# Three attention layers and a top-1 expert feed-forward in raw Bass

A Trainium2 kernel in raw Bass, and a series of changes to it. Each change is traced through the code, then its result is given.

The kernel runs 48 attention blocks, 16 sequences in each of a self, a cross and an FFN layer, and then routes every row to one of 8 experts. The tensor, scalar and vector engines walk the same loop `for b in range(LAST_SLOT)` and do their parts of several blocks per slot, so that scores, exponentials, output sums and projections of neighbouring blocks overlap. Scores live in three pairs of PSUM banks that `pair_turns()` hands round between maxima and exponentials, while the banks `work` and `small` serve the transposes and projections. On the tensor engine `claim` waits for the semaphore count that the bank's previous holder left in `let_go`. Other ordering between engines is by counted semaphores, most of them one per kind of step.

## The inputs

The reference program's inputs, by name, type and shape:

~~~text
x: float32 [16, 128, 128]
ctx_1024: float32 [16, 128, 128]
fside_Bx16xSxS2_0: float32 [16, 16, 128, 128]
L0_xattn_Wq: float32 [128, 128]
L0_xattn_bq: float32 [128]
L0_xattn_Wk: float32 [128, 128]
L0_xattn_bk: float32 [128]
L0_xattn_Wv: float32 [128, 128]
L0_xattn_bv: float32 [128]
L0_xattn_Wo: float32 [128, 128]
L0_xattn_bo: float32 [128]
L0_ffn_ln1_g: float32 [128]
L0_ffn_ln1_b: float32 [128]
L0_ffn_ln2_g: float32 [128]
L0_ffn_ln2_b: float32 [128]
L0_ffn_wq: float32 [128, 128]
L0_ffn_bq: float32 [128]
L0_ffn_wk: float32 [128, 128]
L0_ffn_bk: float32 [128]
L0_ffn_wv: float32 [128, 128]
L0_ffn_bv: float32 [128]
L0_ffn_wo: float32 [128, 128]
L0_ffn_bo: float32 [128]
L0_ffn_gate_w: float32 [128, 8]
L0_ffn_gate_b: float32 [8]
L0_ffn_w1: float32 [8, 128, 512]
L0_ffn_b1: float32 [8, 512]
L0_ffn_w2: float32 [8, 512, 128]
L0_ffn_b2: float32 [8, 128]
~~~

## The kernel

This version passes the check below. Parts that the changes do not touch are left out, as marked.

~~~python
import numpy as np
from contextlib import ExitStack
import concourse.bass as bass
from concourse import mybir
B, S, D = 16, 128, 128
NH, HD = 16, 8
E, F = 8, 512
FC = F // 128
EPS = 1e-5
SCALE = HD ** -0.5
G = 4
NG = NH // G
PAIR = 2 * S
VS = 16
MASKED = -1e30
NB = 3 * B
NP = NB // 2
FIRST_CROSS, FIRST_FFN = B, 2 * B
CROSS_PAIR, FFN_PAIR = B // 2, B
NRING, NBIAS, NVAUG, NBIASED = 4, 5, 8, 3
TILE = 128
NTILES = B * S // TILE + E - 1
TBUF = 4
WIDTH = 2 * D + 1
SELF, CROSS, FFN = 0, 1, 2
FIRST_STEP, LAST_STEP = 0, 1
BIAS_AT = {4: 16, 6: 17, 8: 18, 10: 19, 12: 20}
LAST_NORMS = {42: 0, 43: 1, 44: 2, 45: 3, 46: 4, 47: 5, 49: 6, 51: 7}
LAST_SLOT = 52
def layer(b):
    return b // B
def player(q):
    return 2 * q // B
def projected_first(b):
    c = b - 4 if b <= 35 else b - 3
    return c if FIRST_CROSS <= c < NB else None
def projected_second(b):
    return 32 if b == 35 else None
def pair_turns():
    turns = []
    for b in range(NB):
        if FIRST_CROSS <= b + 2 < NB:
            turns += [("max", b + 2, 0), ("max", b + 2, 1)]
        turns += [("exp", b, 0), ("exp", b, 1)]
    return {turn: n % 3 for n, turn in enumerate(turns)}
PAIR_BANKS = pair_turns()
def wait(eng, sem, value):
    if value > 0:
        eng.wait_ge(sem, value)
def build(nc, a, out):
    f32, bf16, i32 = mybir.dt.float32, mybir.dt.bfloat16, mybir.dt.int32
    ALU, ACT, AX = mybir.AluOpType, mybir.ActivationFunctionType, mybir.AxisListType
    ctx = ExitStack()
    with ctx:
        def sb(name, shape, dt=f32):
            return ctx.enter_context(nc.sbuf_tensor(name, shape, dt))
        def sem(name):
            return ctx.enter_context(nc.semaphore(name))
        def bank(name):
            return ctx.enter_context(nc.psum_tensor(name, [128, 512], f32))
# ... lines 61 to 134 left out
        pair_banks = ctx.enter_context(nc.psum_tensor("pair_banks", [128, 6, 512], f32))
# ... lines 136 to 140 left out
        att_scratch = nc.dram_tensor("att_scratch", (2, NH, S, HD), f32, kind="Internal").ap()
        routed = nc.dram_tensor("routed_rows", (NTILES * TILE, WIDTH), f32, kind="Internal").ap()
# ... lines 143 to 167 left out
        s_vp = sem("v_products")
        s_vself = sem("self_v_ready")
        s_v = sem("v_ready")
        s_mp = sem("max_products")
        s_mfree = sem("max_bank_read")
        s_rmax = sem("row_maxes")
        s_sub = sem("maxes_subtracted")
        s_mhi = sem("max_high_part")
        s_mparts = sem("max_parts")
        s_mtr = sem("max_transposed")
        s_maxT = sem("maxT_ready")
        s_e = sem("scores_ready")
        s_p = sem("probs_ready")
        s_pv = sem("outputs_added")
        s_out = sem("out_copied")
        s_otr = sem("out_transposed")
        s_inv = sem("rowsum_inverted")
        s_att = sem("attention_ready")
        s_attw = [sem(f"attention_written{i}") for i in range(2)]
        s_attr = [sem(f"attention_rows_loaded{i}") for i in range(2)]
        s_atr = sem("attention_transposed")
        s_attT = sem("attT_ready")
        s_oproj = sem("out_projected")
        s_res = sem("residual_done")
        s_g = sem("gate_products")
# ... lines 193 to 213 left out
        WEIGHTS = 15 * 16
        MOE_LOADS = (2 * E + 2) * 16
        block = ctx.enter_context(nc.Block())
        def tile_range(s, ahead):
            return 0 <= s + ahead < NTILES
        def norm_pair(q):
            return q - NP if q >= NP else None
        def prep_bank(q):
            return small if q == 1 else work
        def pair(kind, b, half):
            p = PAIR_BANKS[kind, b, half]
            return pair_banks[:, 2 * p:2 * p + 2, :]
        def bank_of(kind, b, g):
            return pair_banks[:, 2 * PAIR_BANKS[kind, b, g // 2] + g % 2, :]
        def pair_done(eng, q):
            if q < 0:
                return
            if player(q) == CROSS:
                eng.wait_ge(s_mp, 4 * (q - CROSS_PAIR) + 4)
            else:
                eng.wait_ge(s_e, 4 * q + 4)
        @block.sync
        def _(sp):
            xr = a["x"].rearrange("b s d -> s b d")
            def load_ctx(q):
                i, n = q % 2, 2 * q - B
                if q - 2 >= CROSS_PAIR:
                    sp.wait_ge(s_t, q - 1)
                sp.dma_start(ctx_in[:, i, :, :], a["ctx"][n:n + 2].rearrange("b s d -> s b d")).then_inc(s_ctx[i], 16)
            def load_expert(b):
                e = (b - FIRST_FFN - 1) // 2
                if b == FIRST_FFN + 1:
                    sp.wait_ge(s_mfree, 2 * B)
                if b % 2 == 1:
                    sp.dma_start(w1[:, e, :], a["w1"][e]).then_inc(s_moe, 16)
                else:
                    sp.dma_start(w2[:, e, :, :], a["w2"][e].rearrange("(c p) h -> p c h", p=128)).then_inc(s_moe, 16)
            def write_attention(c):
                sp.wait_ge(s_att, c + 1)
                if c - 2 >= FIRST_CROSS:
                    sp.wait_ge(s_attr[c % 2], 16 * ((c - 2 - B) // 2 + 1))
                sp.dma_start(att_scratch[c % 2].rearrange("h t d -> t h d"),
                             att[:, c % 2, :].rearrange("p (h d) -> p h d", d=HD)).then_inc(s_attw[c % 2], 16)
            def read_attention(c):
                sp.wait_ge(s_attw[c % 2], 16 * ((c - B) // 2 + 1))
                if c - 2 >= FIRST_CROSS:
                    sp.wait_ge(s_atr, c - 2 - B + 1)
                sp.dma_start(att_rows[:, c % 2, :],
                             att_scratch[c % 2].rearrange("h (a r) d -> (h a) (r d)", a=HD)).then_inc(s_attr[c % 2], 16)
            def write_filler(t):
                tiles = slice(t * 8, min(t * 8 + 8, NTILES))
                n = tiles.stop - tiles.start
                sp.wait_ge(s_pool_const, 8)
                sp.dma_start(routed.rearrange("(t p) w -> p t w", p=TILE)[:, tiles, :],
                             filler[:].unsqueeze(1).to_broadcast([128, n, WIDTH])).then_inc(s_fill, 16)
            weights = [(wx[k][:], a["w_" + k]) for k in wx]
            weights.append((cols[:], a["cols"]))
            weights += [(rows[:, i, :], a[k].partition_broadcast(128)) for i, k in enumerate(("xbv", "xbo", "fbv", "fbo"))]
            weights += [(gate_w[:, 0:E], a["gate_w"]), (gate_b[:], a["gate_b"].partition_broadcast(128))]
            def load_weights(first, last):
                for dst, src in weights[first:last]:
                    sp.dma_start(dst, src).then_inc(s_w, 16)
# ... lines 276 to 294 left out
            def load_values(i):
                wait(sp, s_xT, i + 1 - TBUF)
                sp.dma_start(tile_xn[:, i % TBUF, :],
                             routed[i * TILE:(i + 1) * TILE, 0:D]).then_inc(s_values[i % TBUF], 16)
            def load_residuals(i):
                wait(sp, s_stored[i % TBUF], i // TBUF * 16)
                sp.dma_start(tile_res[:, i % TBUF, :],
                             routed[i * TILE:(i + 1) * TILE, D:WIDTH]).then_inc(s_residuals[i % TBUF], 16)
# ... lines 303 to 310 left out
        def _(pool):
# ... lines 312 to 329 left out
            def mask_lanes(dst, src):
                return nc.gpsimd.tensor_tensor(dst, src.unsqueeze(1).to_broadcast([128, G, PAIR]),
                                               in_lane[:].unsqueeze(2).to_broadcast([128, G, PAIR]), ALU.mult)
            def self_queries(q):
                i = q % NRING
                pool.wait_ge(s_selfT, q + 1)
                pair_done(pool, q - NRING)
                mask_lanes(q_lane[:, i, :, :], kT[:, i, :]).then_inc(s_qlane, 1)
            def masked_keys(q):
                i = q % NRING
                pool.wait_ge(s_qkT, q - CROSS_PAIR + 1)
                pair_done(pool, q - NRING)
                mask_lanes(k_lane[:, i, :, :], kT[:, i, :]).then_inc(s_klane, 1)
            def masked_queries(q):
                i = q % NRING
                mask_lanes(q_lane[:, i, :, :], qT[:, i, :]).then_inc(s_qlane, 1)
            def subtract_maxes(b, half):
                i, u, two = b % NBIASED, 2 * (b - B) + half, slice(2 * half, 2 * half + 2)
                pool.wait_ge(s_rmax, u + 1)
                v = biased[:, i, two, :].rearrange("p g (h k) -> p (g h) k", k=S)
                nc.gpsimd.tensor_tensor(v, v, rowmax[:, b % 2, 8 * half:8 * half + 8].unsqueeze(2).to_broadcast([128, 8, S]),
                                        ALU.subtract).then_inc(s_sub, 1)
# ... lines 352 to 361 left out
            def self_values(q):
                pool.wait_ge(s_xn, q + 1)
                wait(pool, s_pv, 2 * q - 6)
                for s in range(2):
                    last = nc.gpsimd.tensor_copy(vaug[:, (2 * q + s) % NVAUG, :, 0:3:2, 0:HD],
                                                 xn[:, q % 2, s, :].rearrange("p (h i d) -> p h i d", i=2, d=HD))
                last.then_inc(s_vself, 1)
            def cross_residuals(q):
                pool.wait_ge(s_xn, q + 1)
                for n in (2 * q - B, 2 * q - B + 1):
                    last = nc.gpsimd.tensor_tensor(x_sb[:, n, :], x_sb[:, n, :], rows[:, 1, :], ALU.add)
                last.then_inc(s_resbias, 1)
# ... lines 374 to 385 left out
            def rows_sum(j):
                two = slice(2 * j, 2 * j + 2)
                nc.gpsimd.tensor_tensor(rows_out[:, two, D:2 * D], x_sb[:, two, :], y_sb[:, two, :],
                                        ALU.add).then_inc(s_rr, 1)
# ... lines 390 to 397 left out
            nc.gpsimd.affine_select(out=in_head[:], in_=in_head[:], compare_op=ALU.is_ge, fill=0.0, base=0,
                                    pattern=[[-HD, G], [-G * HD, NG]], channel_multiplier=1).then_inc(s_lane, 1)
            pool.wait_ge(s_lane, 2)
            nc.gpsimd.affine_select(out=in_head[:], in_=in_head[:], compare_op=ALU.is_ge, fill=0.0, base=HD - 1,
                                    pattern=[[HD, G], [G * HD, NG]], channel_multiplier=-1).then_inc(s_lane, 1)
            inverse_deviation(0)
            nc.gpsimd.affine_select(out=causal[:], in_=causal[:], compare_op=ALU.is_ge, fill=MASKED, base=0,
                                    pattern=[[0, G], [1, S]], channel_multiplier=-1).then_inc(s_ident, 1)
            inverse_deviation(1)
            pool.wait_ge(s_lane, 4)
# ... lines 408 to 464 left out
            pool.wait_ge(s_fill, 3 * 16)
            pool.wait_ge(s_rr, NP - FFN_PAIR)
            pool.wait_ge(s_pool_const, 9)
            pool.wait_ge(s_xn, NP + 8)
            pool.wait_ge(s_route, 1)
            for n in range(B):
                nc.gpsimd.indirect_dma_start(
                    out=routed, out_offset=bass.IndirectOffsetOnAxis(ap=position_i[:, n:n + 1], axis=0),
                    in_=rows_out[:, n, :], in_offset=None).then_inc(s_routed, 16)
            for i in range(NTILES):
                buf = i % TBUF
                pool.wait_ge(s_sum, i + 1)
                nc.gpsimd.indirect_dma_start(
                    out=out.rearrange("b s d -> (b s) d"),
                    out_offset=bass.IndirectOffsetOnAxis(ap=tile_res[:, buf, :].bitcast(i32)[:, D:D + 1], axis=0),
                    in_=tile_res[:, buf, 0:D], in_offset=None,
                    bounds_check=B * S - 1, oob_is_err=False).then_inc(s_stored[buf], 16)
        @block.tensor
        def _(pe):
            def mm(o, lhsT, rhs, start=True, stop=True, **kw):
                return nc.tensor.matmul(o, lhsT, rhs, start=start, stop=stop, **kw)
            def tr(o, src, stop=True):
                return nc.tensor.matmul(o, src, ident[:], start=True, stop=stop, is_transpose=True)
            let_go = {}
            def claim(bank):
                if bank in let_go:
                    pe.wait_ge(*let_go[bank])
            def transposes(q):
                bk = prep_bank(q)
                claim("small" if q == 1 else "work")
                pe.wait_ge(s_xn, q + 1)
                for s in range(2):
                    last = tr(bk[:, s * S:(s + 1) * S], xn[:, q % 2, s, :])
                if player(q) == CROSS:
                    pe.wait_ge(s_ctx[q % 2], 16 * ((q - CROSS_PAIR) // 2 + 1))
                    for s in range(2):
                        last = tr(bk[:, PAIR + s * S:PAIR + (s + 1) * S], ctx_in[:, q % 2, s, :])
                last.then_inc(s_t, 1)
                if player(q) == SELF:
                    let_go["small" if q == 1 else "work"] = s_selfT, q + 1
                else:
                    let_go["work"] = s_hT, q - CROSS_PAIR + 1
            def qk_products(q):
                cross = player(q) == CROSS
                wq, wk = ("xq", "xk") if cross else ("fq", "fk")
                claim("work")
                pe.wait_ge(s_hT, q - CROSS_PAIR + 1)
                pe.wait_ge(s_wq, 2)
                mm(work[:, 0:PAIR], wx[wq][:], hT[:, 0, :])
                mm(work[:, PAIR:2 * PAIR], wx[wk][:], hT[:, 1 if cross else 0, :]).then_inc(s_qkp, 1)
                let_go["work"] = s_qkT, q - CROSS_PAIR + 1
            def v_products(q):
                cross = player(q) == CROSS
                claim("small")
                for s in range(2):
                    last = mm(small[:, s * S:(s + 1) * S], hT[:, 1 if cross else 0, s * S:(s + 1) * S],
                              wx["xv" if cross else "fv"][:])
                last.then_inc(s_vp, 1)
                let_go["small"] = s_v, q - CROSS_PAIR + 1
            def last_transposes(j):
                claim("work")
                pe.wait_ge(s_xn, NP + j + 1)
                for s in range(2):
                    last = tr(work[:, s * S:(s + 1) * S], rows_out[:, 2 * j + s, 0:D])
                last.then_inc(s_t, 1)
                let_go["work"] = s_hn2, j + 1
            def gate(j):
                claim("work")
                pe.wait_ge(s_hn2, j + 1)
                for s in range(2):
                    last = mm(work[:, s * S:(s + 1) * S], hn2T[:, j % 2, s * S:(s + 1) * S], gate_w[:])
                last.then_inc(s_g, 1)
                let_go["work"] = s_logits, j + 1
            def row_products(kind, b, still, moving, start):
                i, s = b // 2 % NRING, b % 2
                done = []
                for g in range(NG):
                    rows_of = slice(G * HD * g, G * HD * (g + 1))
                    done.append(mm(bank_of(kind, b, g).rearrange("p (h k) -> p h k", h=G),
                                   still[rows_of, i, s * S:(s + 1) * S], moving[rows_of, i, :, s * S:(s + 1) * S],
                                   start=start, stop=kind == "max" or layer(b) == SELF, tile_position=(G * HD * g, 0)))
                return done
            def self_scores(b):
                for g in range(NG):
                    if g % 2 == 0:
                        claim(PAIR_BANKS["exp", b, g // 2])
                    mm(bank_of("exp", b, g), identb[:], causal[:].rearrange("p g k -> p (g k)"), stop=False)
                pe.wait_ge(s_qlane, b // 2 + 1)
                done = row_products("exp", b, kT, q_lane, start=False)
                for half in range(2):
                    done[2 * half + 1].then_inc(s_e, 1)
                    let_go[PAIR_BANKS["exp", b, half]] = s_p, 2 * b + half + 1
            def cross_scores(b, half):
                claim(PAIR_BANKS["exp", b, half])
                pe.wait_ge(s_sub, 2 * (b - B) + half + 1)
                for g in (2 * half, 2 * half + 1):
                    for h in range(G):
                        last = tr(bank_of("exp", b, g)[:, h * S:(h + 1) * S],
                                  biased[:, b % NBIASED, g, h * S:(h + 1) * S])
                last.then_inc(s_e, 1)
                let_go[PAIR_BANKS["exp", b, half]] = s_p, 2 * b + half + 1
            def ffn_scores(b):
                for half in range(2):
                    claim(PAIR_BANKS["exp", b, half])
                pe.wait_ge(s_qlane, CROSS_PAIR + b // 2 - FFN_PAIR + 1)
                row_products("exp", b, kT, q_lane, start=True)
            def less_maxes(b):
                pe.wait_ge(s_maxT, b - FIRST_FFN + 1)
                for h in range(G):
                    for g in range(NG):
                        rows_of = slice(G * HD * g, G * HD * (g + 1))
                        last = mm(bank_of("exp", b, g)[:, h * S:(h + 1) * S], pick[rows_of, h, :],
                                  maxT[rows_of, b % 2, :], start=False, stop=h == G - 1, tile_position=(G * HD * g, 0))
                        if h == G - 1 and g % 2 == 1:
                            last.then_inc(s_e, 1)
                for half in range(2):
                    let_go[PAIR_BANKS["exp", b, half]] = s_p, 2 * b + half + 1
            def score_maxes(b):
                for half in range(2):
                    claim(PAIR_BANKS["max", b, half])
                pe.wait_ge(s_klane, b // 2 - CROSS_PAIR + 1)
                done = row_products("max", b, qT, k_lane, start=True)
                for half in range(2):
                    done[2 * half + 1].then_inc(s_mp, 1)
                    let_go[PAIR_BANKS["max", b, half]] = s_mfree, 2 * (b - B) + half + 1
            def max_transposed(b):
                claim("small")
                pe.wait_ge(s_mparts, b - FIRST_FFN + 1)
                nc.tensor.transpose(small[:].bitcast(bf16)[:, 0:128], maxparts[:], identb[:]).then_inc(s_mtr, 1)
                let_go["small"] = s_maxT, b - FIRST_FFN + 1
            def add_outputs(b):
# ... lines 596 to 599 left out
                else:
                    pe.wait_ge(s_v, b // 2 - CROSS_PAIR + 1)
                for two in range(2):
                    for i in range(2):
# ... lines 604 to 611 left out
            def out_transposed(b):
                claim("small")
                pe.wait_ge(s_out, b + 1)
                for two in range(2):
                    last = tr(small[:, two * S:(two + 1) * S], outT[:, b % 2, two * S:(two + 1) * S])
                last.then_inc(s_otr, 1)
                let_go["small"] = s_att, b + 1
            def attention_transposed(b):
                claim("small")
                if layer(b) == CROSS:
                    pe.wait_ge(s_attr[b % 2], 16 * ((b - B) // 2 + 1))
                else:
                    pe.wait_ge(s_att, b + 1)
                tr(small[:, 0:S], (att_rows if layer(b) == CROSS else att)[:, b % 2, :]).then_inc(s_atr, 1)
                let_go["small"] = s_attT, b - B + 1
            def out_projected(b):
                claim("small")
                pe.wait_ge(s_attT, b - B + 1)
                last = mm(small[:, 0:D], attT[:], wx["xo" if layer(b) == CROSS else "fo"][:])
                last.then_inc(s_oproj, 1)
                let_go["small"] = s_res, b + 1
            pe.wait_ge(s_ident, 4)
            for q in range(3):
                transposes(q)
            pe.wait_ge(s_ident, 5)
            pe.wait_ge(s_dve_const, 2)
            for b in range(LAST_SLOT):
# ... lines 639 to 658 left out
                        max_transposed(b + 1)
                else:
                    if b - 2 < NB:
                        out_transposed(b - 2)
                    if b - 1 < NB:
                        add_outputs(b - 1)
                    if b + 1 < NB:
                        max_transposed(b + 1)
                    if b < NB:
                        ffn_scores(b)
                    if values:
                        v_products(q + 2)
                    elif c is not None:
                        attention_transposed(c)
                    if b < NB:
                        less_maxes(b)
                if c is not None and b < FIRST_FFN:
                    attention_transposed(c)
                if b % 2 == 1 and CROSS_PAIR <= q + 3 < NP:
                    qk_products(q + 3)
                if b % 2 == 0 and q + 3 < NP:
                    transposes(q + 3)
                if b >= FIRST_FFN and values:
                    attention_transposed(c)
                if c is not None:
                    out_projected(c)
                if projected_second(b) is not None:
                    attention_transposed(projected_second(b))
                    out_projected(projected_second(b))
                if b in LAST_NORMS:
                    if LAST_NORMS[b] > 0:
                        gate(LAST_NORMS[b] - 1)
                    last_transposes(LAST_NORMS[b])
            gate(7)
            pe.wait_ge(s_onehot, 1)
            mm(small[:, 0:B * E], before[:], onehot[:].rearrange("p b e -> p (b e)"))
            mm(small[:, B * E:2 * B * E], ones[:], onehot[:].rearrange("p b e -> p (b e)")).then_inc(s_rank, 1)
            def tile_transposed(i):
                pe.wait_ge(s_values[i % TBUF], i // TBUF * 16 + 16)
                wait(pe, s_tT, i - 1)
                tr((work, small)[i % 2][:, 0:S], tile_xn[:, i % TBUF, :]).then_inc(s_xT, 1)
            def hidden(i):
                pe.wait_ge(s_tT, i + 1)
# ... lines 702 to 709 left out
            def expert_output(i):
                e = pe.value_load(tile_expert_i[0:1, i:i + 1], min_val=0, max_val=E - 1)
                pe.wait_ge(s_midA, i + 1)
                pe.wait_ge(s_midD, i + 1)
                wait(pe, s_moe_out, i - 1)
                for c in range(FC):
                    last = mm(obk[i % 2][:, 0:D], midT[:, i % 2, c * S:(c + 1) * S],
                              w2[:, bass.ds(e, 1), c, :].rearrange("p o d -> p (o d)"), start=c == 0, stop=c == FC - 1)
                last.then_inc(s_dn, 1)
# ... lines 719 to 730 left out
        def _(act):
            def normalise(q):
                i, j, first = q % 2, norm_pair(q), 2 * q % B
                act.wait_ge(s_shift, q + 1)
                if j is None:
                    wait(act, s_t, q - 1)
                    if q >= 2 and player(q - 2) == SELF:
                        act.wait_ge(s_vself, q - 1)
                kind = 1 if j is None and player(q) == FFN else 0
                for s in range(2):
                    src = (x_sb if j is None else y_sb)[:, first + s, :]
                    dst = xn[:, i, s, :] if j is None else rows_out[:, 2 * j + s, 0:D]
                    last = nc.scalar.activation(dst, src, ACT.Identity, bias=shift[:, i, s:s + 1],
                                                scale=rstd[:, i, kind, s:s + 1])
                last.then_inc(s_xn, 1)
            def take_hT(q):
                act.wait_ge(s_t, q + 1)
                wait(act, s_vp, q - CROSS_PAIR)
                if player(q) == CROSS:
                    nc.scalar.copy(hT[:].rearrange("p a k -> p (a k)"), work[:]).then_inc(s_hT, 1)
                else:
                    nc.scalar.activation(hT[:, 0, :], work[:, 0:PAIR], ACT.Identity,
                                         bias=cols[:, 5:6], scale=cols[:, 4:5]).then_inc(s_hT, 1)
            def take_selfT(q):
                act.wait_ge(s_t, q + 1)
                pair_done(act, q - NRING)
                nc.scalar.copy(kT[:, q % NRING, :], prep_bank(q)[:, 0:PAIR]).then_inc(s_selfT, 1)
            def take_qk(q):
                first = 0 if player(q) == CROSS else 2
                act.wait_ge(s_qkp, q - CROSS_PAIR + 1)
                pair_done(act, q - NRING)
                for side, dst in enumerate((qT, kT)):
                    last = nc.scalar.activation(dst[:, q % NRING, :], work[:, side * PAIR:(side + 1) * PAIR],
                                                ACT.Identity, bias=cols[:, first + side:first + side + 1], scale=1.0)
                last.then_inc(s_qkT, 1)
            def exponentials(b, half):
                act.wait_ge(s_e, 2 * b + half + 1)
                wait(act, s_pv, b - 1)
                nc.scalar.activation(probs[:, b % 2, 2 * half:2 * half + 2, :], pair("exp", b, half), ACT.Exp,
                                     scale=1.0 if layer(b) == CROSS else SCALE).then_inc(s_p, 1)
            def take_out(b):
                act.wait_ge(s_pv, b + 1)
                wait(act, s_otr, b - 1)
                nc.scalar.copy(outT[:, b % 2, :], work[:, 0:2 * S]).then_inc(s_out, 1)
            def take_attT(b):
                act.wait_ge(s_atr, b - B + 1)
                nc.scalar.copy(attT[:], small[:, 0:S]).then_inc(s_attT, 1)
            def take_hn2T(j):
                act.wait_ge(s_t, NP + j + 1)
                nc.scalar.activation(hn2T[:, j % 2, :], work[:, 0:PAIR], ACT.Identity,
                                     bias=cols[:, 7:8], scale=cols[:, 6:7]).then_inc(s_hn2, 1)
            def load_bias(b):
                i = b % NBIAS
                if b - NBIAS >= FIRST_CROSS:
                    act.wait_ge(s_mfree, 2 * (b - NBIAS - B) + 2)
                nc.scalar.dma_start(bias_in[:, i, :, :],
                             a["bias"][b - B].rearrange("h q k -> q h k")).then_inc(s_bias[i], 16)
            normalise(0)
            normalise(1)
            take_selfT(0)
            normalise(2)
            take_selfT(1)
            take_selfT(2)
            for b in range(LAST_SLOT):
                q, c = b // 2, projected_first(b)
                if b % 2 == 0 and q + 3 < NP:
                    normalise(q + 3)
                if b in LAST_NORMS:
                    normalise(NP + LAST_NORMS[b])
                if b < FIRST_FFN:
                    exponentials(b, 0)
                if b in BIAS_AT:
                    load_bias(BIAS_AT[b])
                elif FIRST_CROSS <= b and b + NBIAS < FIRST_FFN:
                    load_bias(b + NBIAS)
                if b < FIRST_FFN:
                    exponentials(b, 1)
                if 0 <= b - 1 < NB:
                    take_out(b - 1)
                later = b % 2 == 0 and FIRST_FFN <= b and q + 2 < NP
                if c is not None and not later:
                    take_attT(c)
                if FIRST_FFN <= b < NB:
                    exponentials(b, 0)
                if b % 2 == 1 and CROSS_PAIR <= q + 3 < NP:
                    take_qk(q + 3)
                if b % 2 == 0 and q + 3 < NP:
                    if player(q + 3) == SELF:
                        take_selfT(q + 3)
                    else:
                        take_hT(q + 3)
                if c is not None and later:
                    take_attT(c)
                if FIRST_FFN <= b < NB:
                    exponentials(b, 1)
                if projected_second(b) is not None:
                    take_attT(projected_second(b))
                if b in LAST_NORMS:
                    take_hn2T(LAST_NORMS[b])
            def take_tile(i):
                act.wait_ge(s_xT, i + 1)
                wait(act, s_up, i - 1)
                nc.scalar.activation(hn2T_tile[:, i % 2, :], (work, small)[i % 2][:, 0:S], ACT.Identity,
                                     bias=cols[:, 7:8], scale=cols[:, 6:7]).then_inc(s_tT, 1)
            def rectify(i):
                e = act.value_load(tile_expert_i[0:1, i:i + 1], min_val=0, max_val=E - 1)
                act.wait_ge(s_up, i + 1)
                wait(act, s_dn, i - 1)
                for c in range(2):
                    last = nc.scalar.activation(midT[:, i % 2, c * S:(c + 1) * S], sbk[i % 2][:, c * S:(c + 1) * S],
                                                ACT.Relu, bias=b1_cols[:, bass.ds(e, 1), c], scale=1.0)
                last.then_inc(s_midA, 1)
            act.wait_ge(s_moe, MOE_LOADS)
            act.wait_ge(s_route, 1)
            take_tile(0)
            take_tile(1)
# ... lines 847 to 851 left out
        def _(dve):
            def norm_stats(q):
                j = norm_pair(q)
                rows_in = x_sb if j is None else y_sb
                first = 2 * q % B
                if q == 0:
                    dve.wait_ge(s_x[0], 16)
                elif q == 1:
                    dve.wait_ge(s_x[1], 16)
                elif q == 3:
                    dve.wait_ge(s_x[2], 16)
                if j is not None or player(q) != SELF:
                    dve.wait_ge(s_res, 2 * q - B + 2)
                wait(dve, s_xn, q - 1)
                wait(dve, s_mv, q)
                if FFN_PAIR <= q - 2 < NP:
                    dve.wait_ge(s_y, q - 2 - FFN_PAIR + 1)
                for s in range(2):
                    last = nc.vector.bn_stats(stats[:, s, :], rows_in[:, first + s, :])
                last.then_inc(s_stats, 1)
                dve.wait_ge(s_stats, q + 1)
                for s in range(2):
                    last = nc.vector.bn_aggr(meanvar[:, q % 2, s, :], stats[:, s, :])
                last.then_inc(s_mv, 1)
            def take_values(q):
                dve.wait_ge(s_vp, q - CROSS_PAIR + 1)
                wait(dve, s_pv, 2 * q - 6)
                row = rows[:, 0 if player(q) == CROSS else 2, :]
                for s in range(2):
                    last = nc.vector.tensor_tensor(vaug[:, (2 * q + s) % NVAUG, :, 0:3:2, 0:HD],
                                                   small[:, s * S:(s + 1) * S].rearrange("p (h i d) -> p h i d", i=2, d=HD),
                                                   row.rearrange("p (h i d) -> p h i d", i=2, d=HD), ALU.add)
                last.then_inc(s_v, 1)
            def row_maxes(b, half, step):
                i, u, two = b % NBIASED, 2 * (b - B) + half, slice(2 * half, 2 * half + 2)
                peak = rowmax[:, b % 2, 8 * half:8 * half + 8]
                banks = pair("max", b, half)
                if layer(b) == CROSS and step == FIRST_STEP:
                    if half == 0:
                        dve.wait_ge(s_bias[b % NBIAS], 16 * ((b - B) // NBIAS + 1))
                    dve.wait_ge(s_mp, u + 1)
                    if b - NBIASED >= FIRST_CROSS:
                        dve.wait_ge(s_e, 2 * (b - NBIASED) + half + 1)
                    nc.vector.tensor_tensor(biased[:, i, two, :], banks,
                                            bias_in[:, b % NBIAS, 8 * half:8 * half + 8, :].rearrange(
                                                "p (g h) k -> p g (h k)", g=2), ALU.add).then_inc(s_mfree, 1)
                elif layer(b) == CROSS:
                    dve.wait_ge(s_mfree, u + 1)
                    if b - 2 >= FIRST_CROSS:
                        dve.wait_ge(s_sub, u - 3)
                    nc.vector.tensor_reduce(peak, biased[:, i, two, :].rearrange("p g (h k) -> p (g h) k", k=S),
                                            AX.X, ALU.max).then_inc(s_rmax, 1)
                elif step == FIRST_STEP:
                    dve.wait_ge(s_mp, u + 1)
                    if b - 2 < FIRST_FFN:
                        dve.wait_ge(s_sub, 2 * (b - 2 - B) + half + 1)
                    else:
                        dve.wait_ge(s_mparts, b - 2 - FIRST_FFN + 1)
                    nc.vector.tensor_reduce(peak, banks.rearrange("p g (h k) -> p (g h) k", k=S),
                                            AX.X, ALU.max).then_inc(s_mfree, 1)
            def take_maxT(b):
                dve.wait_ge(s_mtr, b - FIRST_FFN + 1)
                if b - 2 >= FIRST_FFN:
                    dve.wait_ge(s_e, 2 * (b - 2) + 2)
                nc.vector.tensor_copy(maxT[:, b % 2, :], small[:].bitcast(bf16)[:, 0:128]).then_inc(s_maxT, 1)
            def take_logits(j):
                dve.wait_ge(s_g, j + 1)
                nc.vector.tensor_tensor(logits[:, 2 * j:2 * j + 2, :],
                                        work[:, 0:2 * S].rearrange("p (s e) -> p s e", s=2)[:, :, 0:E],
                                        gate_b[:].unsqueeze(1).to_broadcast([128, 2, E]), ALU.add).then_inc(s_logits, 1)
            def attention(b):
                dve.wait_ge(s_otr, b + 1)
                o = small[:, 0:2 * S].rearrange("p (h c) -> p h c", c=VS)
                nc.vector.reciprocal(rowsum_inv[:], o[:, :, HD]).then_inc(s_inv, 1)
                dve.wait_ge(s_inv, b + 1)
                if layer(b - 2) == CROSS:
                    dve.wait_ge(s_attw[b % 2], 16 * ((b - 2 - B) // 2 + 1))
                elif layer(b - 2) == FFN:
                    dve.wait_ge(s_atr, b - 2 - B + 1)
                nc.vector.tensor_tensor(att[:, b % 2, :].rearrange("p (h d) -> p h d", d=HD), o[:, :, 0:HD],
                                        rowsum_inv[:].unsqueeze(2).to_broadcast([128, NH, HD]),
                                        ALU.mult).then_inc(s_att, 1)
                if layer(b) == SELF:
                    dve.wait_ge(s_att, b + 1)
                    nc.vector.tensor_tensor(x_sb[:, b, :], x_sb[:, b, :], att[:, b % 2, :],
                                            ALU.add).then_inc(s_res, 1)
            def residual(b):
                res = x_sb if layer(b) == CROSS else y_sb
                dve.wait_ge(s_resbias, b // 2 - CROSS_PAIR + 1)
                dve.wait_ge(s_oproj, b - B + 1)
                r = res[:, b % B, :]
                nc.vector.tensor_tensor(r, small[:, 0:D], r, ALU.add).then_inc(s_res, 1)
            nc.vector.memset(vaug[:], 0.0).then_inc(s_chain, 1)
            dve.wait_ge(s_chain, 1)
# ... lines 946 to 949 left out
            dve.wait_ge(s_lane, 3)
            nc.vector.tensor_reduce(in_lane[:], in_head[:], AX.X, ALU.add).then_inc(s_lane, 1)
            dve.wait_ge(s_ident, 4)
            nc.vector.tensor_copy(identb[:], ident[:]).then_inc(s_dve_const, 1)
            norm_stats(1)
            norm_stats(2)
            for b in range(LAST_SLOT):
                q = b // 2
                maxes = FIRST_CROSS <= b + 2 < NB
                for c in (projected_first(b - 1), projected_second(b - 1)):
                    if c is not None:
                        residual(c)
                if b == 0:
                    norm_stats(3)
                if b in LAST_NORMS:
                    norm_stats(NP + LAST_NORMS[b])
                if maxes:
                    row_maxes(b + 2, 0, FIRST_STEP)
                if 0 <= b - 2 < NB:
                    attention(b - 2)
                if b == 4:
                    nc.vector.memset(maxparts[:], 0.0).then_inc(s_dve_const, 1)
                    nc.vector.memset(ones[:], 1.0).then_inc(s_dve_const, 1)
                    nc.vector.memset(gate_w[:, E:128], 0.0).then_inc(s_dve_const, 1)
                    nc.vector.memset(prefix[:], 0.0).then_inc(s_chain, 1)
                    nc.vector.memset(starts[:], 0.0).then_inc(s_chain, 1)
                if b == 8:
                    dve.wait_ge(s_w, WEIGHTS)
                    nc.vector.tensor_scalar(cols[:, 0:1], cols[:, 0:1], SCALE, None, ALU.mult).then_inc(s_wq, 1)
                    nc.vector.tensor_scalar(wx["xq"][:], wx["xq"][:], SCALE, None, ALU.mult).then_inc(s_wq, 1)
                    dve.wait_ge(s_dve_const, 5)
                    dve.wait_ge(s_wq, 2)
                    dve.wait_ge(s_pool_const, 10)
                    nc.vector.tensor_reduce(row_lane[:], in_row[:], AX.X, ALU.add).then_inc(s_dve_const, 1)
                    dve.wait_ge(s_dve_const, 6)
                    nc.vector.tensor_scalar(pick[:], row_lane[:].unsqueeze(2).to_broadcast([128, G, S]), -1.0, None,
# ... lines 986 to 1003 left out
            def link(ins):
                chain[0] += 1
                ins.then_inc(s_chain, 1)
                dve.wait_ge(s_chain, chain[0])
# ... lines 1008 to 1016 left out
            nc.vector.scalar_tensor_tensor(
                out=onehot[:], in0=over_e(first_best[:]), scalar=float(E), in1=over_b(expert_no[:]),
                op0=ALU.add, op1=ALU.is_equal).then_inc(s_onehot, 1)
            dve.wait_ge(s_rank, 1)
            half_b, half_e = B // 2, E // 2
# ... lines 1022 to 1047 left out
            link(nc.vector.tensor_reduce(tile_expert[:], started[:], AX.X, ALU.add))
            nc.vector.tensor_scalar(tile_expert_i[:], tile_expert[:], -1.0, None, ALU.add).then_inc(s_route, 1)
            dve.wait_ge(s_route, 1)
            dve.wait_ge(s_moe, MOE_LOADS)
            chosen = {}
            def copy_w1(i):
                e = chosen[i] = dve.value_load(tile_expert_i[0:1, i:i + 1], min_val=0, max_val=E - 1)
                wait(dve, s_up, i - 1)
                nc.vector.tensor_copy(w1_tile[:, i % 2, :],
                                      w1[:, bass.ds(e, 1), :].rearrange("p o f -> p (o f)")).then_inc(s_w1, 1)
# ... lines 1058 to 1066 left out
            def tile_summed(i):
                e = chosen[i]
                dve.wait_ge(s_dn, i + 1)
                wait(dve, s_sum, i - 1)
                nc.vector.tensor_tensor(moe[:, i % 2, :], obk[i % 2][:, 0:D],
                                        b2_rows[:, bass.ds(e, 1), :].rearrange("p o d -> p (o d)"),
                                        ALU.add).then_inc(s_moe_out, 1)
                dve.wait_ge(s_moe_out, i + 1)
                dve.wait_ge(s_residuals[i % TBUF], i // TBUF * 16 + 16)
                r = tile_res[:, i % TBUF, 0:D]
                nc.vector.tensor_tensor(r, r, moe[:, i % 2, :], ALU.add).then_inc(s_sum, 1)
            copy_w1(0)
            copy_w1(1)
# ... lines 1080 to 1086 left out
def kernel(**inputs):
# ... lines 1088 to 1104 left out
    aps = {k: nc.dram_tensor("in_" + k, v.shape, mybir.dt.from_np(v.dtype), kind="ExternalInput").ap()
           for k, v in arrays.items()}
    out = nc.dram_tensor("out", (B, S, D), mybir.dt.float32, kind="ExternalOutput").ap()
# ... lines 1108 to 1111 left out
~~~

## The check

Each version is built for the chip and then run in the instruction-level simulator with its race detector on. The run must end, and the outputs must be finite and agree with the reference within bounds. A version can fail by a data race (a PSUM bank conflict among them), a semaphore race, a deadlock, NaN or inf, wrong values, a read of memory that it has not written, or a refusal by the build. The simulator fills memory that was never written with NaN and refuses most reads of bytes that still belong to an earlier tile.

## Change 1, to the kernel above

This one passes the check and is taken as given; a later change starts from it.

~~~diff
--- before.py
+++ after.py
@@ -177,6 +177,7 @@
         s_mtr = sem("max_transposed")
         s_maxT = sem("maxT_ready")
         s_e = sem("scores_ready")
+        s_masked = sem("second_half_masked")
         s_p = sem("probs_ready")
         s_pv = sem("outputs_added")
         s_out = sem("out_copied")
@@ -764,7 +765,10 @@
                                                 ACT.Identity, bias=cols[:, first + side:first + side + 1], scale=1.0)
                 last.then_inc(s_qkT, 1)
             def exponentials(b, half):
-                act.wait_ge(s_e, 2 * b + half + 1)
+                if layer(b) == SELF and half == 1:
+                    act.wait_ge(s_masked, b + 1)
+                else:
+                    act.wait_ge(s_e, 2 * b + half + 1)
                 wait(act, s_pv, b - 1)
                 nc.scalar.activation(probs[:, b % 2, 2 * half:2 * half + 2, :], pair("exp", b, half), ACT.Exp,
                                      scale=1.0 if layer(b) == CROSS else SCALE).then_inc(s_p, 1)
@@ -909,6 +913,12 @@
                         dve.wait_ge(s_mparts, b - 2 - FIRST_FFN + 1)
                     nc.vector.tensor_reduce(peak, banks.rearrange("p g (h k) -> p (g h) k", k=S),
                                             AX.X, ALU.max).then_inc(s_mfree, 1)
+            def mask_second_half(b):
+                dve.wait_ge(s_ident, 5)
+                dve.wait_ge(s_e, 2 * b + 2)
+                banks = pair("exp", b, 1)
+                nc.vector.tensor_tensor(banks, banks, causal[:].rearrange("p g k -> p (g k)").unsqueeze(1).to_broadcast(
+                    [128, 2, G * S]), ALU.add).then_inc(s_masked, 1)
             def take_maxT(b):
                 dve.wait_ge(s_mtr, b - FIRST_FFN + 1)
                 if b - 2 >= FIRST_FFN:
@@ -965,6 +975,8 @@
                     norm_stats(NP + LAST_NORMS[b])
                 if maxes:
                     row_maxes(b + 2, 0, FIRST_STEP)
+                if b < FIRST_CROSS:
+                    mask_second_half(b)
                 if 0 <= b - 2 < NB:
                     attention(b - 2)
                 if b == 4:
~~~

## Change 2, on top of change 1

~~~diff
--- before.py
+++ after.py
@@ -543,15 +543,15 @@
                     rows_of = slice(G * HD * g, G * HD * (g + 1))
                     done.append(mm(bank_of(kind, b, g).rearrange("p (h k) -> p h k", h=G),
                                    still[rows_of, i, s * S:(s + 1) * S], moving[rows_of, i, :, s * S:(s + 1) * S],
-                                   start=start, stop=kind == "max" or layer(b) == SELF, tile_position=(G * HD * g, 0)))
+                                   start=g >= 2 if start is None else start, stop=kind == "max" or layer(b) == SELF, tile_position=(G * HD * g, 0)))
                 return done
             def self_scores(b):
-                for g in range(NG):
-                    if g % 2 == 0:
-                        claim(PAIR_BANKS["exp", b, g // 2])
+                claim(PAIR_BANKS["exp", b, 0])
+                for g in range(2):
                     mm(bank_of("exp", b, g), identb[:], causal[:].rearrange("p g k -> p (g k)"), stop=False)
+                claim(PAIR_BANKS["exp", b, 1])
                 pe.wait_ge(s_qlane, b // 2 + 1)
-                done = row_products("exp", b, kT, q_lane, start=False)
+                done = row_products("exp", b, kT, q_lane, start=None)
                 for half in range(2):
                     done[2 * half + 1].then_inc(s_e, 1)
                     let_go[PAIR_BANKS["exp", b, half]] = s_p, 2 * b + half + 1
~~~

The change drops the `causal` matmuls for groups 2 and 3 in `self_scores`, whose row products now start their own accumulation, leaving that half's mask to `mask_second_half`. Two things are to be checked: whether `start` in `row_products` makes groups 2 and 3 overwrite old bank contents while groups 0 and 1 accumulate, and whether `exponentials` reads each half only after its mask is in.

In `row_products` the expression `g >= 2 if start is None else start` gives False for groups 0 and 1 and True for 2 and 3; the other callers still pass True. `bank_of` gives every group a bank of 512 fp32 columns, and each product covers all 512 columns on 128 partitions. The Trainium skill's page "PSUM — Partial Sum Buffer" says that a starting matmul clears the written bits of its bank and overwrites. Groups 0 and 1 get that from the `causal` matmul and then add. Groups 2 and 3 get it from the row product, after `claim(PAIR_BANKS["exp", b, 1])`, so no earlier contents remain.

`exponentials(b, 0)` waits for `s_e` at `2 * b + 1`, raised by `done[1]`; matmuls complete in program order, so both `causal` matmuls and both products are in. `exponentials(b, 1)` waits for `s_masked` at `b + 1`, raised once per block by `mask_second_half(b)`, which itself waits for `done[3]` through `s_e` at `2 * b + 2`. The tensor engine retakes that pair only at `s_p` `2 * b + 2`.

Verdict: it passes the check.

Result: the version passed the check.

## Change 3, to the kernel above

~~~diff
--- before.py
+++ after.py
@@ -515,12 +515,13 @@
                 let_go["work"] = s_qkT, q - CROSS_PAIR + 1
             def v_products(q):
                 cross = player(q) == CROSS
-                claim("small")
+                name, bk = ("small", small) if cross else ("work", work)
+                claim(name)
                 for s in range(2):
-                    last = mm(small[:, s * S:(s + 1) * S], hT[:, 1 if cross else 0, s * S:(s + 1) * S],
+                    last = mm(bk[:, s * S:(s + 1) * S], hT[:, 1 if cross else 0, s * S:(s + 1) * S],
                               wx["xv" if cross else "fv"][:])
                 last.then_inc(s_vp, 1)
-                let_go["small"] = s_v, q - CROSS_PAIR + 1
+                let_go[name] = s_v, q - CROSS_PAIR + 1
             def last_transposes(j):
                 claim("work")
                 pe.wait_ge(s_xn, NP + j + 1)
@@ -668,7 +669,7 @@
                         ffn_scores(b)
                     if values:
                         v_products(q + 2)
-                    elif c is not None:
+                    if c is not None:
                         attention_transposed(c)
                     if b < NB:
                         less_maxes(b)
@@ -678,8 +679,6 @@
                     qk_products(q + 3)
                 if b % 2 == 0 and q + 3 < NP:
                     transposes(q + 3)
-                if b >= FIRST_FFN and values:
-                    attention_transposed(c)
                 if c is not None:
                     out_projected(c)
                 if projected_second(b) is not None:
@@ -807,8 +806,7 @@
                     exponentials(b, 1)
                 if 0 <= b - 1 < NB:
                     take_out(b - 1)
-                later = b % 2 == 0 and FIRST_FFN <= b and q + 2 < NP
-                if c is not None and not later:
+                if c is not None:
                     take_attT(c)
                 if FIRST_FFN <= b < NB:
                     exponentials(b, 0)
@@ -819,8 +817,6 @@
                         take_selfT(q + 3)
                     else:
                         take_hT(q + 3)
-                if c is not None and later:
-                    take_attT(c)
                 if FIRST_FFN <= b < NB:
                     exponentials(b, 1)
                 if projected_second(b) is not None:
@@ -877,9 +873,10 @@
                 dve.wait_ge(s_vp, q - CROSS_PAIR + 1)
                 wait(dve, s_pv, 2 * q - 6)
                 row = rows[:, 0 if player(q) == CROSS else 2, :]
+                bk = small if player(q) == CROSS else work
                 for s in range(2):
                     last = nc.vector.tensor_tensor(vaug[:, (2 * q + s) % NVAUG, :, 0:3:2, 0:HD],
-                                                   small[:, s * S:(s + 1) * S].rearrange("p (h i d) -> p h i d", i=2, d=HD),
+                                                   bk[:, s * S:(s + 1) * S].rearrange("p (h i d) -> p h i d", i=2, d=HD),
                                                    row.rearrange("p (h i d) -> p h i d", i=2, d=HD), ALU.add)
                 last.then_inc(s_v, 1)
             def row_maxes(b, half, step):
~~~

The change moves the FFN value products from `small` to `work` and issues `attention_transposed` and `take_attT` at one earlier point in every FFN slot. Two things are to be checked: whether the `work` claim in `v_products` is always released by work that does not itself wait on later tensor-engine instructions, and whether `attention_transposed` and `take_attT` run once per block in matching order.

In the even slots 32 to 42 the tensor engine issues `add_outputs(b - 1)`, `max_transposed(b + 1)`, `ffn_scores(b)` and then `v_products(q + 2)`. What `work` holds there is copied by `take_out(b - 1)`, which waits for `s_pv` at `b` and `s_otr` at `b - 2`, both from matmuls already issued. In these slots the scalar engine issues that copy ahead of both `exponentials`, so it needs nothing of `less_maxes(b)`, which follows `v_products`. The next claim, in `transposes(q + 3)` or, in slot 42, `last_transposes(0)`, waits for `s_v` at `q - 5`; `take_values(q + 2)` raises it and itself waits only for `s_vp` and an older `s_pv`.

`attention_transposed(c)` now has one place below slot 32, one from slot 32 on, and the `projected_second` call in slot 35. Blocks 16 to 31 go in slots 20 to 35, block 32 at the end of slot 35, blocks 33 to 47 in slots 36 to 50: 32 calls. `take_attT` runs through the same list, and its wait `b - B + 1` is the call's ordinal. From slot 32 on its call for `c` precedes `exponentials(b, 0)`, as `attention_transposed(c)` precedes `less_maxes(b)`.

Verdict: it passes the check.

Result: the version passed the check.

## Change 4, on top of change 3

~~~diff
--- before.py
+++ after.py
@@ -25,7 +25,7 @@
 SELF, CROSS, FFN = 0, 1, 2
 FIRST_STEP, LAST_STEP = 0, 1
 BIAS_AT = {4: 16, 6: 17, 8: 18, 10: 19, 12: 20}
-LAST_NORMS = {42: 0, 43: 1, 44: 2, 45: 3, 46: 4, 47: 5, 49: 6, 51: 7}
+LAST_NORMS = {42: 0, 43: 1, 44: 2, 45: 3, 46: 4, 47: 5, 50: 6, 51: 7}
 LAST_SLOT = 52
 def layer(b):
     return b // B
@@ -177,6 +177,7 @@
         s_mtr = sem("max_transposed")
         s_maxT = sem("maxT_ready")
         s_e = sem("scores_ready")
+        s_masked = sem("second_half_masked")
         s_p = sem("probs_ready")
         s_pv = sem("outputs_added")
         s_out = sem("out_copied")
@@ -543,15 +544,15 @@
                     rows_of = slice(G * HD * g, G * HD * (g + 1))
                     done.append(mm(bank_of(kind, b, g).rearrange("p (h k) -> p h k", h=G),
                                    still[rows_of, i, s * S:(s + 1) * S], moving[rows_of, i, :, s * S:(s + 1) * S],
-                                   start=start, stop=kind == "max" or layer(b) == SELF, tile_position=(G * HD * g, 0)))
+                                   start=g >= 2 if start is None else start, stop=kind == "max" or layer(b) == SELF, tile_position=(G * HD * g, 0)))
                 return done
             def self_scores(b):
-                for g in range(NG):
-                    if g % 2 == 0:
-                        claim(PAIR_BANKS["exp", b, g // 2])
+                claim(PAIR_BANKS["exp", b, 0])
+                for g in range(2):
                     mm(bank_of("exp", b, g), identb[:], causal[:].rearrange("p g k -> p (g k)"), stop=False)
+                claim(PAIR_BANKS["exp", b, 1])
                 pe.wait_ge(s_qlane, b // 2 + 1)
-                done = row_products("exp", b, kT, q_lane, start=False)
+                done = row_products("exp", b, kT, q_lane, start=None)
                 for half in range(2):
                     done[2 * half + 1].then_inc(s_e, 1)
                     let_go[PAIR_BANKS["exp", b, half]] = s_p, 2 * b + half + 1
@@ -679,6 +680,8 @@
                     qk_products(q + 3)
                 if b % 2 == 0 and q + 3 < NP:
                     transposes(q + 3)
+                if b >= FIRST_FFN and values:
+                    attention_transposed(c)
                 if c is not None:
                     out_projected(c)
                 if projected_second(b) is not None:
@@ -792,10 +795,6 @@
             take_selfT(2)
             for b in range(LAST_SLOT):
                 q, c = b // 2, projected_first(b)
-                if b % 2 == 0 and q + 3 < NP:
-                    normalise(q + 3)
-                if b in LAST_NORMS:
-                    normalise(NP + LAST_NORMS[b])
                 if b < FIRST_FFN:
                     exponentials(b, 0)
                 if b in BIAS_AT:
@@ -804,10 +803,16 @@
                     load_bias(b + NBIAS)
                 if b < FIRST_FFN:
                     exponentials(b, 1)
+                    if b % 2 == 0:
+                        normalise(q + 3)
                 if 0 <= b - 1 < NB:
                     take_out(b - 1)
                 if c is not None:
                     take_attT(c)
+                if FIRST_FFN <= b and b % 2 == 0 and q + 3 < NP:
+                    normalise(q + 3)
+                if b in LAST_NORMS:
+                    normalise(NP + LAST_NORMS[b])
                 if FIRST_FFN <= b < NB:
                     exponentials(b, 0)
                 if b % 2 == 1 and CROSS_PAIR <= q + 3 < NP:
@@ -906,6 +911,12 @@
                         dve.wait_ge(s_mparts, b - 2 - FIRST_FFN + 1)
                     nc.vector.tensor_reduce(peak, banks.rearrange("p g (h k) -> p (g h) k", k=S),
                                             AX.X, ALU.max).then_inc(s_mfree, 1)
+            def mask_second_half(b):
+                dve.wait_ge(s_ident, 5)
+                dve.wait_ge(s_e, 2 * b + 2)
+                banks = pair("exp", b, 1)
+                nc.vector.tensor_tensor(banks, banks, causal[:].rearrange("p g k -> p (g k)").unsqueeze(1).to_broadcast(
+                    [128, 2, G * S]), ALU.add).then_inc(s_masked, 1)
             def take_maxT(b):
                 dve.wait_ge(s_mtr, b - FIRST_FFN + 1)
                 if b - 2 >= FIRST_FFN:
@@ -962,6 +973,8 @@
                     norm_stats(NP + LAST_NORMS[b])
                 if maxes:
                     row_maxes(b + 2, 0, FIRST_STEP)
+                if b < FIRST_CROSS:
+                    mask_second_half(b)
                 if 0 <= b - 2 < NB:
                     attention(b - 2)
                 if b == 4:
~~~

The change moves second-half self-attention masking to `mask_second_half`, issues `normalise` later on the scalar engine, shifts one last norm, and adds an `attention_transposed` call after `transposes`. Two things are to be checked: whether `normalise` in its new place still raises `s_xn` without a cycle of waits, and whether `s_atr` advances exactly once per block, as `take_attT` and `attention` count it.

Below slot 32 `normalise(q + 3)` now follows `exponentials(b, 1)` and precedes `take_selfT` or `take_hT`. From slot 32 on it follows `take_attT(c)`, whose `attention_transposed(c)` stands ahead of `transposes(q + 3)`, the waiter on `s_xn`. There it needs nothing issued behind that transpose.

`s_atr` does not keep its count. In a slot from 32 on with `values` set, `attention_transposed(c)` runs after `v_products(q + 2)` and again past the place of `transposes(q + 3)`. The extra increment lets the next block's `take_attT` pass before its own transpose.

Block 0 fails long before that. `exponentials(0, 1)` still uses `act.wait_ge(s_e, 2 * b + half + 1)`, a wait for 2, and `mask_second_half(0)` waits for `s_e` at 2 as well. `s_masked` is raised, but no line waits for it. One matmul releases both engines onto pair 1, banks 2 and 3 of `pair_banks` on 128 partitions: one reads while the other writes. The Trainium skill's page "PSUM — Partial Sum Buffer" calls this an unarbitrated collision. Groups 2 and 3 also lack the `causal` matmul, so the exponentials can take unmasked scores.

Verdict: it fails with a data race.

Result: the version failed with a data race.

~~~text
PsumBankConflict: PSUM bank conflict (core 0): Activation READ(pair_banks) and the earlier DVE WRITE(pair_banks) both use PSUM bank 2, partitions 0-31, and nothing orders them: the earlier instruction is DVE instruction #22 and engine Activation is only synchronized with DVE instructions through #17. Two engines may not access one 2048-byte PSUM bank within the same 32-partition quadrant at the same time, reads included and whether or not their bytes overlap (here partitions 0-127 on DVE and 0-127 on Activation): the bank is one single-ported RAM per partition and the hardware does not arbitrate. On trn2 the NEFF runs to completion and NRT reports TRAINIUM_NC_ERROR_TYPE_PSUM_COLLISION (NRT_EXEC_COMPLETED_WITH_ERR, code 1004), a colliding read can return corrupted data and a colliding Activation or DVE write is mostly dropped; measured for every pairing of a PE write, an Activation read or write and a DVE read or write in one block, clean across quadrants and across banks. Order the two with a semaphore wait, or put them on different banks. (neuron-cc's scheduler fences such pairs, in a pass concourse does not run; Tile serializes the accesses to each PSUM bank.)
[cut]
~~~

## Change 5, on top of change 2

~~~diff
--- before.py
+++ after.py
@@ -516,12 +516,13 @@
                 let_go["work"] = s_qkT, q - CROSS_PAIR + 1
             def v_products(q):
                 cross = player(q) == CROSS
-                claim("small")
+                name, bk = ("small", small) if cross else ("work", work)
+                claim(name)
                 for s in range(2):
-                    last = mm(small[:, s * S:(s + 1) * S], hT[:, 1 if cross else 0, s * S:(s + 1) * S],
+                    last = mm(bk[:, s * S:(s + 1) * S], hT[:, 1 if cross else 0, s * S:(s + 1) * S],
                               wx["xv" if cross else "fv"][:])
                 last.then_inc(s_vp, 1)
-                let_go["small"] = s_v, q - CROSS_PAIR + 1
+                let_go[name] = s_v, q - CROSS_PAIR + 1
             def last_transposes(j):
                 claim("work")
                 pe.wait_ge(s_xn, NP + j + 1)
@@ -669,7 +670,7 @@
                         ffn_scores(b)
                     if values:
                         v_products(q + 2)
-                    elif c is not None:
+                    if c is not None:
                         attention_transposed(c)
                     if b < NB:
                         less_maxes(b)
@@ -679,8 +680,6 @@
                     qk_products(q + 3)
                 if b % 2 == 0 and q + 3 < NP:
                     transposes(q + 3)
-                if b >= FIRST_FFN and values:
-                    attention_transposed(c)
                 if c is not None:
                     out_projected(c)
                 if projected_second(b) is not None:
@@ -799,7 +798,7 @@
                 q, c = b // 2, projected_first(b)
                 if b % 2 == 0 and q + 3 < NP:
                     normalise(q + 3)
-                if b in LAST_NORMS:
+                if b in LAST_NORMS and b < NB:
                     normalise(NP + LAST_NORMS[b])
                 if b < FIRST_FFN:
                     exponentials(b, 0)
@@ -811,9 +810,10 @@
                     exponentials(b, 1)
                 if 0 <= b - 1 < NB:
                     take_out(b - 1)
-                later = b % 2 == 0 and FIRST_FFN <= b and q + 2 < NP
-                if c is not None and not later:
+                if c is not None:
                     take_attT(c)
+                if b in LAST_NORMS and b >= NB:
+                    normalise(NP + LAST_NORMS[b])
                 if FIRST_FFN <= b < NB:
                     exponentials(b, 0)
                 if b % 2 == 1 and CROSS_PAIR <= q + 3 < NP:
@@ -823,8 +823,6 @@
                         take_selfT(q + 3)
                     else:
                         take_hT(q + 3)
-                if c is not None and later:
-                    take_attT(c)
                 if FIRST_FFN <= b < NB:
                     exponentials(b, 1)
                 if projected_second(b) is not None:
@@ -881,9 +879,10 @@
                 dve.wait_ge(s_vp, q - CROSS_PAIR + 1)
                 wait(dve, s_pv, 2 * q - 6)
                 row = rows[:, 0 if player(q) == CROSS else 2, :]
+                bk = small if player(q) == CROSS else work
                 for s in range(2):
                     last = nc.vector.tensor_tensor(vaug[:, (2 * q + s) % NVAUG, :, 0:3:2, 0:HD],
-                                                   small[:, s * S:(s + 1) * S].rearrange("p (h i d) -> p h i d", i=2, d=HD),
+                                                   bk[:, s * S:(s + 1) * S].rearrange("p (h i d) -> p h i d", i=2, d=HD),
                                                    row.rearrange("p (h i d) -> p h i d", i=2, d=HD), ALU.add)
                 last.then_inc(s_v, 1)
             def row_maxes(b, half, step):
~~~

The change moves FFN value products from `small` to `work`, issues `attention_transposed` and `take_attT` at one earlier point in FFN slots, and places the last two `normalise` calls after `take_attT`. Two things are to be checked: whether `work` is free of unread data whenever `v_products` or its next user writes it, and whether the new scalar-engine order leaves no cycle with the tensor engine's waits.

Each printed user of `work` up to `gate(7)` claims it before writing and leaves its reader's count in `let_go`. In the even slots 32 to 42 `v_products(q + 2)` makes the claim behind `add_outputs(b - 1)`, where `transposes(q + 3)`, or `last_transposes(0)` in slot 42, made it in the version it starts from, so the copy in `take_out(b - 1)` is over. It then leaves `s_v` at `q - 5`. `take_values` reads `bk`, now `work` for FFN pairs, and raises `s_v` once per pair from pair 8, so pair 18 brings 11. `transposes(q + 3)`, or `last_transposes(0)` in slot 42, claims on that count.

On the scalar engine these slots up to 40 run `take_out(b - 1)`, `take_attT(c)`, `exponentials(b, 0)`, `take_hT(q + 3)`. Their sources come in the same order: `add_outputs(b - 1)`, `attention_transposed(c)`, `less_maxes(b)`, `transposes(q + 3)`. In slot 49 `normalise(30)` follows `take_attT(46)`, fed by `attention_transposed(46)`, which precedes `last_transposes(6)` and its wait for `s_xn` at 31. In slot 51 `c` is `None`, so `normalise(31)` waits only for `s_shift`. None of these waits on its own successor.

Verdict: it passes the check.

Result: the version passed the check.
